# A change to a kernel

A Trainium2 kernel in Tile for eight cores. Each change is traced through the code before it is run; then its result is given, and at the end why.

## The inputs

From the reference program:

~~~python
kernel_name = 'mk_xattn_ffn_d1_seqx_r2_340537'
~~~

The reference program's inputs, by name, type and shape, before any split over the cores:

~~~text
x: bfloat16 [8, 512, 2048]
ctx_4096: bfloat16 [8, 512, 2048]
L0_ffn_W: bfloat16 [2048, 2048]
L0_ffn_bias: bfloat16 [2048]
L0_ffn_A: bfloat16 [16, 16, 2048]
L0_ffn_Bf: bfloat16 [16, 2048, 16]
L0_ffn_coeffs: bfloat16 [16]
L0_ffn_scales: bfloat16 [16]
~~~

## The kernel

This version passes the check below.

~~~python
import numpy as np
import concourse.bass as bass
import concourse.tile as tile
from concourse import mybir
from concourse.libnrt import (
    PhysicalAddress,
    get_dma_mask_from_physical,
    logical_to_physical_core_id,
)
BF = mybir.dt.bfloat16
FH = mybir.dt.float16
F32 = mybir.dt.float32
OP = mybir.AluOpType
ACT = mybir.ActivationFunctionType
ENG = mybir.EngineType
GROUPS = [list(range(8))]
P = 128
CORES = ("core_a", "core_b", "hbm")
def input_shard_spec():
    return {
        "x": (CORES, None, None),
        "ctx_4096": (CORES, None, None),
        "L0_ffn_W": (CORES, None),
        "L0_ffn_Bf": (None, CORES, None),
    }
def _bases():
    s = 1 / np.sqrt(512.0)
    ks = np.concatenate([[256], np.arange(1, 256)])[None, :]
    cyc, odd = 2 * np.pi * ks / 512, 2 * np.pi * (2 * np.arange(256)[None, :] + 1) / 1024
    j = np.arange(256)[:, None]
    h = np.where(j == 0, 0.5, 1.0)
    FC, FS, NC, NS = (s * f(w * (j - 255.5)) for w in (cyc, odd) for f in (np.cos, np.sin))
    KC, KS, KN, KM = (s * f(w * j) * h for w in (cyc, odd) for f in (np.cos, np.sin))
    FC[:, 0] = 0
    KS[:, 0] = 0
    dc = np.zeros((256, 128))
    dc[:, 0] = h[:, 0] / 1024
    last = np.zeros((128, 128))
    last[0, 0] = 0.5
    wr = np.where(ks.T == 256, 1.0, 2.0)
    t = np.arange(256)[None, :] + 0.5
    IC, IS = wr * np.cos(cyc.T * t), -wr * np.sin(cyc.T * t)
    IC[0] = 0
    HC, HS = np.cos(odd.T * t), -np.sin(odd.T * t)
    fold = lambda m: m.reshape(2, 128, -1).transpose(1, 0, 2).reshape(128, -1)
    fwd = np.concatenate([fold(m) for m in (FC, FS, KC, KS, dc)] + [last] + [fold(m) for m in (KN, KM, NC, NS)], 1)
    inv = np.concatenate([fold(m) for m in (IC, IS, IC / 2, IS / 2, HC, HS)], 1)
    eye = np.eye(128)
    eyes = np.concatenate([eye, eye, eye, -eye], 1)
    return (a.astype(np.float16) for a in (fwd, inv, eyes))
def kernel(tc, ins, outs):
    nc = tc.nc
    x, ctx = ins["x"], ins["ctx_4096"]
    W, A, Bf = ins["L0_ffn_W"], ins["L0_ffn_A"], ins["L0_ffn_Bf"]
    out = outs[0]
    fwd_np, inv_np, eyes_np = _bases()
    fwd_d = nc.inline_tensor(fwd_np, name="fwd_basis")
    inv_d = nc.inline_tensor(inv_np, name="inv_basis")
    eyes_d = nc.inline_tensor(eyes_np, name="eyes")
    NFW = fwd_np.shape[1]
    flip_d = nc.dram_tensor("flip", [256, 2048], FH)
    land = nc.dram_tensor("land", [4, 2, 8, P, 1024], BF)
    from contextlib import ExitStack
    with ExitStack() as es:
        pool = lambda name, bufs=1, **k: es.enter_context(tc.sbuf_pool(name=name, bufs=bufs, **k))
        const = pool("const")
        keep = pool("keep")
        small = pool("small", 4)
        mid = pool("mid")
        dbl = pool("dbl", 2)
        tri = pool("tri", 3)
        ps = es.enter_context(tc.psum_pool(name="ps", bufs=2))
        xt = keep.tile([P, 4, 2048], BF, name="xt")
        x2 = xt[:].bitcast(FH)
        wall = keep.tile([P, 8, 16, 256], FH, name="wall")
        wmine = keep.tile([P, 16, 256], FH, name="wmine")
        fwd = const.tile([P, NFW], FH, name="fwd")
        inv = const.tile([P, 6, 2, 256], FH, name="inv")
        eyes = const.tile([P, 512], FH, name="eyes")
        vl = const.tile([P, 2048], BF, name="vl")
        eyeb = const.tile([P, P], BF, name="eyeb")
        bt = const.tile([P, 2, 256], FH, name="bt")
        eps = const.tile([P, 1], F32, name="eps")
        junk = const.tile([P, 1], F32, name="junk")
        avg = const.tile([P, P], FH, name="avg")
        mrow = const.tile([P, 256], FH, name="mrow")
        xi = const.tile([P, 2], mybir.dt.int32, name="xi")
        ki = const.tile([P, 2, 4], mybir.dt.int32, name="ki")
        ones = const.tile([1, P], FH, name="ones")
        yi = const.tile([P, 2], mybir.dt.int32, name="yi")
        mv1 = const.tile([P, 4, 2], F32, name="mv1")
        rs1 = const.tile([P, 4], F32, name="rs1")
        mr1 = const.tile([P, 4], F32, name="mr1")
        wa = wall[:, 0:2].rearrange("p a j o -> p (a j o)").bitcast(BF).rearrange("p (i d) -> p i d", i=4)
        jk = wall[:, 2, 0:8].rearrange("p j o -> p (j o)")
        tt, ts = nc.vector.tensor_tensor, nc.vector.tensor_scalar
        at = bass.IndirectOffsetOnAxis
        nc.vector.memset(eps[:], 1e-5)
        nc.vector.memset(avg[:], -1 / 2048.0)
        nc.vector.memset(ones[:], 1.0)
        nc.scalar.activation(junk[:], eps[:], ACT.Sqrt)
        nc.gpsimd.iota(xi[:], pattern=[[-P, 2]], base=511, channel_multiplier=-1)
        for j in range(2):
            nc.sync.dma_start(out=xt[:, j, :], in_=x[0, j * P : (j + 1) * P, :])
            nc.gpsimd.indirect_dma_start(out=xt[:, 2 + j, :], out_offset=None, in_=x[0], in_offset=at(ap=xi[:, j : j + 1], axis=0))
        nc.gpsimd.iota(ki[:], pattern=[[-P * 4, 2], [1, 4]], base=1020, channel_multiplier=-4)
        nc.gpsimd.iota(yi[:], pattern=[[-P, 2]], base=255, channel_multiplier=-1)
        kts = []
        def load_ctx(c):
            kt = dbl.tile([P, 4, 512], BF, name="kt")
            nc.sync.dma_start(out=kt[:, 0:2, :], in_=ctx[0, 255:511, c * 512 : (c + 1) * 512].rearrange("(j p) f -> p j f", p=P))
            for j in range(2):
                nc.gpsimd.indirect_dma_start(
                    out=kt[:, 2 + j, :],
                    out_offset=None,
                    in_=ctx[0].rearrange("r (c f) -> (r c) f", c=4),
                    in_offset=at(ap=ki[:, j, c : c + 1], axis=0),
                )
            kts.append(kt)
        nc.sync.dma_start(out=vl[:], in_=ctx[0, 511, :].partition_broadcast(P))
        load_ctx(0)
        nc.sync.dma_start(out=fwd[:, 0:2432], in_=fwd_d[:, 0:2432])
        nc.sync.dma_start(out=inv[:], in_=inv_d[:, :].rearrange("p (m t f) -> p m t f", m=6, t=2))
        load_ctx(1)
        nc.sync.dma_start(out=fwd[:, 2432:NFW], in_=fwd_d[:, 2432:NFW])
        nc.sync.dma_start(out=eyes[:], in_=eyes_d[:, :])
        bfl = small.tile([P, 2, 256], BF, name="bfl", bufs=1)
        cw = small.tile([P, 2, 2], BF, name="cw", bufs=1)
        wv = small.tile([P, 2], F32, name="wv", bufs=1)
        nc.sync.dma_start(out=wa[:, 0:2, :], in_=W[:, :].rearrange("(h p) d -> p h d", p=P))
        for h in range(2):
            nc.sync.dma_start(
                out=bfl[:, h, :].rearrange("p (e r) -> p e r", e=16),
                in_=Bf[:, h * P : (h + 1) * P, :].rearrange("e o r -> o e r"),
            )
            for i, nm in enumerate(("L0_ffn_coeffs", "L0_ffn_scales")):
                src = ins[nm][h * 8 : (h + 1) * 8].unsqueeze(1).unsqueeze(2).to_broadcast([8, 16, 1])
                nc.sync.dma_start(out=cw[:, h, i : i + 1], in_=src)
        nc.sync.dma_start(out=wa[:, 2:4, :], in_=A[:, :, :].rearrange("e r d -> (e r) d").rearrange("(h p) d -> p h d", p=P))
        FC, FS, KC, KS, KN, KM, NC, NS = range(8)
        fb = lambda m, t, f: fwd[:, m * 512 + (m >= 4) * 384 + t * 256 + f * P :][:, 0:P]
        IC, IS, GC, GS, HC, HS = range(6)
        vl2 = vl[:].bitcast(FH)
        def dft(dst, m, src, extra=()):
            pt = ps.tile([P, 2, 512], F32, name="dftps", tag="a")
            for f in range(2):
                mms = [(fb(m, t, f), src[:, t, :]) for t in range(2)] + (list(extra) if f == 0 else [])
                for i, (a, b) in enumerate(mms):
                    nc.tensor.matmul(pt[:, f, :], lhsT=a, rhs=b, start=(i == 0), stop=(i == len(mms) - 1))
            nc.scalar.copy(dst, pt[:])
        KF, K, QF, Q, S = ([None] * 4 for _ in range(5))
        def k_fold(c, eng):
            cs = slice(c * 512, (c + 1) * 512)
            kt = kts[c]
            nc.scalar.mul(vl2[:, cs], vl[:, cs], 2.0)
            ke, ko = mid.tile([P, 2, 512], FH, name="ke"), kt[:, 0:2, :].bitcast(FH)
            KF[c] = ke, ko
            eng.tensor_tensor(out=ke[:], in0=kt[:, 0:2, :], in1=kt[:, 2:4, :], op=OP.add)
            eng.tensor_tensor(out=ke[:], in0=ke[:], in1=vl2[:, cs].unsqueeze(1).to_broadcast([P, 2, 512]), op=OP.subtract)
            eng.tensor_tensor(out=ko, in0=kt[:, 0:2, :], in1=kt[:, 2:4, :], op=OP.subtract)
        def k_cyc(c):
            ke, ko = KF[c]
            K[c] = kc, ks = tri.tile([P, 4, 512], FH, name="kc"), tri.tile([P, 4, 512], FH, name="ks")
            dft(kc[:, 0:2], KC, ke)
            const_part = [(fwd[:, 2048 + t * P : 2176 + t * P], ke[:, t, :]) for t in range(2)]
            const_part.append((fwd[0:1, 2304:2432], vl2[0:1, c * 512 : (c + 1) * 512]))
            dft(ks[:, 0:2], KS, ko, const_part)
        def k_odd(c):
            (ke, ko), (kc, ks) = KF[c], K[c]
            dft(kc[:, 2:4], KN, ke)
            dft(ks[:, 2:4], KM, ko)
        def q_fold(c, eng, norm=None):
            cs = slice(c * 512, (c + 1) * 512)
            xn = mid.tile([P, 4, 512], FH, name="xn")
            qe = mid.tile([P, 2, 512], FH, name="qe")
            QF[c] = qe, xn[:, 0:2, :]
            for j in range(4):
                if norm is nc.scalar:
                    nc.scalar.activation(xn[:, j, :], xt[:, j, cs], ACT.Identity, bias=mr1[:, j : j + 1], scale=rs1[:, j : j + 1])
                else:
                    ts(out=xn[:, j, :], in0=xt[:, j, cs], scalar1=mv1[:, j, 0:1], scalar2=rs1[:, j : j + 1], op0=OP.subtract, op1=OP.mult)
            eng.tensor_tensor(out=qe[:], in0=xn[:, 0:2, :], in1=xn[:, 2:4, :], op=OP.add)
            eng.tensor_tensor(out=xn[:, 0:2, :], in0=xn[:, 0:2, :], in1=xn[:, 2:4, :], op=OP.subtract)
        def q_dft(c):
            qe, qo = QF[c]
            Q[c] = qc, qs = mid.tile([P, 2, 512], FH, name="qc"), mid.tile([P, 2, 512], FH, name="qs")
            dft(qc[:], FC, qe)
            dft(qs[:], FS, qo)
        def cross(c):
            (qc, qs), (kc, ks) = Q[c], K[c]
            S[c] = s = mid.tile([P, 2, 2, 512], FH, name="S")
            tt(out=s[:, 0], in0=qc[:], in1=kc[:, 0:2], op=OP.mult)
            tt(out=s[:, 1], in0=qc[:], in1=ks[:, 0:2], op=OP.mult)
            tt(out=qc[:], in0=qs[:], in1=ks[:, 0:2], op=OP.mult)
            tt(out=s[:, 0], in0=s[:, 0], in1=qc[:], op=OP.add)
            tt(out=qs[:], in0=qs[:], in1=kc[:, 0:2], op=OP.mult)
            tt(out=s[:, 1], in0=s[:, 1], in1=qs[:], op=OP.subtract)
        scs = {}
        def corr(c, ct):
            cp = ps.tile([P, 2, 256], F32, name="cp", tag="corr")
            for m in range(2):
                for f in range(2):
                    nc.tensor.matmul(cp[:, m, :], lhsT=S[c][:, m, f, ct * P : (ct + 1) * P], rhs=inv[:, IC + m, f, :], start=(f == 0), stop=(f == 1))
            eo = dbl.tile([P, 2, 256], F32, name="eo")
            nc.scalar.copy(eo[:], cp[:])
            sc = dbl.tile([P, 2, 257], F32, name="sc")
            scs[c, ct] = sc
            flat = sc[:].rearrange("p a b -> p (a b)")
            pool_tt = nc.gpsimd.tensor_tensor
            pool_tt(out=flat[:, 1:256], in0=eo[:, 0, 0:255], in1=eo[:, 1, 0:255], op=OP.add)
            pool_tt(out=flat[:, 257:512], in0=eo[:, 0, 1:256], in1=eo[:, 1, 1:256], op=OP.subtract)
            pool_tt(out=flat[:, 512:513], in0=eo[:, 0, 255:256], in1=eo[:, 1, 255:256], op=OP.add)
            pool_tt(out=flat[:, 0:1], in0=eo[:, 0, 0:1], in1=eo[:, 1, 0:1], op=OP.subtract)
        wns = {}
        def top(c, ct):
            sc = scs[c, ct]
            rest = mid.tile([P, 2, 256], F32, name="rest")
            cp = sc[:, :, 0:256]
            m8 = small.tile([P, 8], F32, name="m8")
            n8 = small.tile([P, 8], F32, name="n8")
            nm = small.tile([P, 2], F32, name="nm")
            ex = tri.tile([P, 2, 256], FH, name="ex")
            nc.vector.max(out=m8[:], in_=cp)
            ts(out=nm[:, 0:1], in0=m8[:, 0:1], scalar1=-1.0, scalar2=None, op0=OP.mult)
            nc.scalar.activation(ex[:], cp, ACT.Exp, bias=nm[:, 0:1], scale=1.0)
            nc.vector.match_replace(out=rest[:], in_to_replace=m8[:], in_values=cp, imm_value=-3.0e38)
            nc.vector.max(out=n8[:], in_=rest[:])
            nc.vector.scalar_tensor_tensor(out=ex[:], in0=cp, scalar=n8[:, 3:4], in1=ex[:], op0=OP.is_ge, op1=OP.mult, accum_out=nm[:, 1:2])
            nc.vector.reciprocal(nm[:, 1:2], nm[:, 1:2])
            wns[c, ct] = ex, nm
        def top_scale(c, ct):
            ex, nm = wns[c, ct]
            nc.scalar.mul(ex[:], ex[:], nm[:, 1:2])
        WF = [None] * 4
        def w_fold(c, ct):
            if ct == 0:
                WF[c] = mid.tile([P, 4, 512], FH, name="wf")
            wn = wns[c, ct][0]
            wp = ps.tile([P, 4, P], F32, name="wp", tag="corr")
            for t in range(2):
                o2 = wp[:, 2 * t : 2 * t + 2, :]
                for h in range(2):
                    nc.tensor.matmul(o2, lhsT=wn[:, h, t * P : (t + 1) * P], rhs=eyes[:, h * 256 : (h + 1) * 256], start=(h == 0), stop=(h == 1))
            nc.scalar.copy(WF[c][:, :, ct * P : (ct + 1) * P], wp[:])
        WS = [None] * 4
        def w_dft(c):
            wfr = WF[c][:].rearrange("p (t e) c -> p e t c", e=2)
            WS[c] = wc, ws = mid.tile([P, 4, 512], FH, name="wc"), mid.tile([P, 4, 512], FH, name="ws")
            dft(wc[:, 0:2], FC, wfr[:, 0])
            dft(ws[:, 0:2], FS, wfr[:, 1])
            dft(wc[:, 2:4], NC, wfr[:, 0])
            dft(ws[:, 2:4], NS, wfr[:, 1])
        PR = [None] * 4
        def conv_mul(c):
            (kc, ks), (wc, ws) = K[c], WS[c]
            pr = mid.tile([P, 4, 512], FH, name="pr")
            PR[c] = pr, kc
            for h in (slice(0, 2), slice(2, 4)):
                tt(out=pr[:, h], in0=kc[:, h], in1=wc[:, h], op=OP.mult)
                tt(out=kc[:, h], in0=kc[:, h], in1=ws[:, h], op=OP.mult)
                tt(out=wc[:, h], in0=ks[:, h], in1=wc[:, h], op=OP.mult)
                tt(out=ws[:, h], in0=ks[:, h], in1=ws[:, h], op=OP.mult)
                tt(out=kc[:, h], in0=kc[:, h], in1=wc[:, h], op=OP.subtract)
                tt(out=pr[:, h], in0=pr[:, h], in1=ws[:, h], op=OP.add)
        cvs, evs, uvs = {}, {}, {}
        def conv(c, i):
            t, o = divmod(i, 2)
            re, im = PR[c]
            cv = cvs[c, i] = ps.tile([P, 512], F32, name="cv", tag="conv")
            g, h = ((GC, re), (HS, im)) if o == 0 else ((HC, re), (GS, im))
            mms = [(inv[:, m, f, t * P : (t + 1) * P], src[:, f + (2 if m >= HC else 0), :]) for m, src in (g, h) for f in range(2)]
            if o == 0:
                mms.insert(0, (ones[:], K[c][1][0:1, 0, :]))
            for k, (a, b) in enumerate(mms):
                nc.tensor.matmul(cv[:], lhsT=a, rhs=b, start=(k == 0), stop=(k == len(mms) - 1))
        def conv_out(c, i, eng=None):
            t, o = divmod(i, 2)
            if o == 0:
                evs[c, t] = mid.tile([P, 2, 512], FH, name="ev")
            ev = evs[c, t]
            nc.scalar.copy(ev[:, o, :], cvs[c, i][:])
            if o == 1:
                eng = eng or nc.gpsimd
                uv = uvs[c, t] = mid.tile([P, 2, 512], FH, name="uv")
                eng.tensor_tensor(out=uv[:, 0, :], in0=ev[:, 0, :], in1=ev[:, 1, :], op=OP.add)
                eng.tensor_tensor(out=uv[:, 1, :], in0=ev[:, 0, :], in1=ev[:, 1, :], op=OP.subtract)
        def residual(c, t):
            both = slice(t, t + 3, 2)
            cs = slice(c * 512, (c + 1) * 512)
            tt(out=x2[:, both, cs], in0=uvs[c, t][:], in1=xt[:, both, cs], op=OP.add)
        def w_small():
            tt(out=wv[:], in0=cw[:, :, 0], in1=cw[:, :, 1], op=OP.mult)
            for g in range(2):
                pt = ps.tile([P, 2, P], BF, name="pt", tag="conv")
                for h in range(2):
                    nc.tensor.transpose(pt[:, h, :], bfl[:, h, g * P : (g + 1) * P], eyeb[:])
                ts(out=bt[:, g, :].rearrange("p (h q) -> p h q", h=2), in0=pt[:], scalar1=wv[:, g : g + 1], scalar2=None, op0=OP.mult)
        def w_eff(j):
            pw = ps.tile([P, 2, 256], F32, name="pw", tag="conv")
            for k in range(2):
                ds = slice((j + k) * P, (j + k + 1) * P)
                for g in range(2):
                    nc.tensor.matmul(pw[:, k, :], lhsT=wa[:, 2 + g, ds], rhs=bt[:, g, :], start=(g == 0), stop=False)
                for h in range(2):
                    nc.tensor.matmul(pw[:, k, h * P : (h + 1) * P], lhsT=wa[:, h, ds], rhs=eyes[:, 0:P], start=False, stop=(h == 1))
            nc.scalar.copy(wmine[:, j : j + 2, :], pw[:])
        def w_centre():
            pm = ps.tile([P, 256], F32, name="pm", tag="conv")
            for j in range(16):
                nc.tensor.matmul(pm[:], lhsT=avg[:], rhs=wmine[:, j, :], start=(j == 0), stop=(j == 15))
            nc.scalar.copy(mrow[:], pm[:])
            for j in range(0, 16, 4):
                nc.gpsimd.tensor_tensor(out=wmine[:, j : j + 4, :], in0=wmine[:, j : j + 4, :], in1=mrow[:].unsqueeze(1).to_broadcast([P, 4, 256]), op=OP.add)
        def w_gather():
            with tc.collective(replica_groups=GROUPS, shared_outs=[wall[:]], sems=1) as cc:
                inc = cc.remote_dma_broadcast_einops(
                    wall[:].rearrange("p r j o -> p r (j o)"),
                    wmine[:].rearrange("p j o -> p (j o)"),
                    remote_sem=cc.sems[0],
                    repeat="R p f -> S p R f",
                )
                cc.wait_inc(cc.sems[0], inc, acquire=[wall[:]])
        order = ExitStack()
        order.enter_context(tc.manual_schedule(engines={ENG.PE, ENG.Activation, ENG.DVE}))
        sm = small.tile([P, 2], F32, name="sm")
        nc.scalar.activation(jk, xt[:, 2, :], ACT.Square, accum_out=sm[:, 1:2])
        nc.scalar.activation(jk, xt[:, 2, :], ACT.Identity, accum_out=sm[:, 0:1])
        for j in (0, 1, 3):
            st = small.tile([P, 4, 6], F32, name="st")
            for c in range(4):
                nc.vector.bn_stats(out=st[:, c, :], in_=xt[:, j, c * 512 : (c + 1) * 512])
            nc.vector.bn_aggr(out=mv1[:, j, :], in_=st[:])
        k_fold(0, nc.vector)
        ts(out=sm[:], in0=sm[:], scalar1=1 / 2048.0, scalar2=None, op0=OP.mult)
        nc.vector.tensor_copy(mv1[:, 2, 0:1], sm[:, 0:1])
        tt(out=mv1[:, 2, 1:2], in0=sm[:, 0:1], in1=sm[:, 0:1], op=OP.mult)
        tt(out=mv1[:, 2, 1:2], in0=sm[:, 1:2], in1=mv1[:, 2, 1:2], op=OP.subtract)
        nc.scalar.activation(rs1[:], mv1[:, :, 1], ACT.Sqrt, bias=eps[:], scale=1.0)
        nc.scalar.activation(junk[:], rs1[:, 0:1], ACT.Exp, scale=0.0)
        nc.vector.reciprocal(rs1[:], rs1[:])
        nc.vector.scalar_tensor_tensor(out=mr1[:], in0=mv1[:, :, 0], scalar=-1.0, in1=rs1[:], op0=OP.mult, op1=OP.mult)
        q_fold(0, nc.vector)
        k_cyc(0)
        q_dft(0)
        k_odd(0)
        q_fold(1, nc.vector)
        k_fold(1, nc.vector)
        cross(0)
        k_cyc(1)
        nc.vector.tensor_copy(eyeb[:], eyes[:, 0:P])
        corr(0, 0)
        corr(0, 1)
        load_ctx(2)
        for c in range(4):
            for i in range(4):
                if c > 0 and i > 0:
                    conv_out(c - 1, i - 1)
                if i < 2:
                    corr(c, i + 2)
                if i == 1 and c < 2:
                    k_fold(c + 2, nc.gpsimd)
                    q_fold(c + 2, nc.vector, nc.scalar)
                top(c, i)
                if i > 0:
                    w_fold(c, i - 1)
                if c > 0:
                    conv(c - 1, i)
                elif i == 0:
                    k_odd(1)
                elif i == 1:
                    q_dft(1)
                    load_ctx(3)
                    w_small()
                else:
                    for j in range(4):
                        w_eff(8 * i - 16 + 2 * j)
                top_scale(c, i)
            if c > 0:
                conv_out(c - 1, 3)
                residual(c - 1, 0)
            w_fold(c, 3)
            if c == 3:
                nc.scalar.activation(junk[:], wns[3, 3][1][:, 1:2], ACT.Sqrt)
            w_dft(c)
            if c < 3:
                cross(c + 1)
            if c > 0:
                residual(c - 1, 1)
            conv_mul(c)
            if c == 0:
                w_centre()
                w_gather()
            if c < 2:
                k_cyc(c + 2)
            if c < 3:
                corr(c + 1, 0)
            if c < 2:
                k_odd(c + 2)
            if c < 3:
                corr(c + 1, 1)
            if c < 2:
                q_dft(c + 2)
        bias = vl
        nc.sync.dma_start(out=bias[:], in_=ins["L0_ffn_bias"][:].partition_broadcast(P))
        xT = lambda l: wmine[:, (l % 2) * 8 : (l % 2) * 8 + 8, :].rearrange("p a (b q) -> p (a b) q", b=2)
        def transp(l, j0, n):
            tp = ps.tile([P, n, P], FH, name="tp", tag="corr")
            for j in range(n):
                nc.tensor.transpose(tp[:, j, :], x2[:, l, (j0 + j) * P : (j0 + j + 1) * P], eyes[:, 0:P])
            nc.scalar.copy(xT(l)[:, j0 : j0 + n, :], tp[:])
        def ffn(fp, l, o0, js):
            for o in range(0, fp.shape[1]):
                for j in js:
                    nc.tensor.matmul(
                        fp[:, o, :].rearrange("p (r o) -> p r o", o=256),
                        lhsT=xT(l)[:, j, :],
                        rhs=wall[:, (o0 + o * 512) // 256 : (o0 + o * 512) // 256 + 2, j, :],
                        start=(j == 0),
                        stop=(j == 15),
                    )
        def rstd2(l):
            mv = small.tile([P, 4], F32, name="mv2")
            st = small.tile([P, 4, 6], F32, name="st")
            for c in range(4):
                nc.vector.bn_stats(out=st[:, c, :], in_=x2[:, l, c * 512 : (c + 1) * 512])
            nc.vector.bn_aggr(out=mv[:, 0:2], in_=st[:])
            nc.scalar.activation(mv[:, 3:4], mv[:, 1:2], ACT.Sqrt, bias=eps[:], scale=1.0)
            nc.vector.reciprocal(mv[:, 3:4], mv[:, 3:4])
            return mv
        def add_bias(l):
            nc.gpsimd.tensor_tensor(out=x2[:, l, :], in0=x2[:, l, :], in1=bias[:], op=OP.add)
        def finish_cols(cc, fp, mv, l, o0, n, sem):
            ob = mid.tile([P, 2048], BF, name="ob", tag=("wc", "ws")[o0 // 1024])
            os_ = slice(o0, o0 + n)
            nc.vector.scalar_tensor_tensor(out=ob[:, 0:n], in0=fp.rearrange("p a b -> p (a b)")[:, 0:n], scalar=mv[:, 3:4], in1=x2[:, l, os_], op0=OP.mult, op1=OP.add)
            ls = slice(l * P, (l + 1) * P)
            ld = land[l, o0 // 1024]
            for arm in tc.SwitchCoreId([ENG.Pool, ENG.SP], n=128):
                r = arm.logical % 8
                base = arm.logical - r
                phys = lambda q: logical_to_physical_core_id(base + q, arm.node_id_4, trn_type="TRN2")
                if r == 0:
                    if l == 0 and o0 == 0:
                        cc.wait_entry_barrier(synchronizes=[land[:]])
                    tot = sum(bin(get_dma_mask_from_physical(phys(q), arm.pa.phys)).count("1") for q in range(1, 8))
                    nc.sync.dma_start(out=out[0, ls, os_], in_=ob[:, 0:n])
                    cc.wait_inc(sem, tot, acquire=[ld])
                    for q in range(1, 8):
                        nc.sync.dma_start(out=out[q, ls, os_], in_=ld[q])
                else:
                    dp = PhysicalAddress.from_phys(phys(0), node_id=arm.node_id_4)
                    cc.remote_dma(
                        ld[r],
                        ob[:, 0:n],
                        remote_sem=sem,
                        pid=dp.pnc,
                        routing_id=dp.rid,
                        dma_engine_mask=get_dma_mask_from_physical(arm.pa.phys, dp.phys),
                    )
        with tc.collective(replica_groups=GROUPS, shared_outs=[land[:]], sems=8) as cc:
            fps = [ps.tile([P, 2, 512], F32, name="fp", tag="a") for _ in range(2)]
            transp(0, 0, 8)
            transp(0, 8, 4)
            ffn(fps[0], 0, 0, range(12))
            transp(1, 0, 8)
            transp(1, 8, 4)
            ffn(fps[1], 0, 1024, range(12))
            conv(3, 0)
            conv_out(3, 0)
            conv(3, 1)
            conv_out(3, 1, nc.vector)
            residual(3, 0)
            conv(3, 2)
            conv_out(3, 2)
            transp(0, 12, 4)
            conv(3, 3)
            conv_out(3, 3, nc.vector)
            residual(3, 1)
            mv = rstd2(0)
            add_bias(0)
            nc.sync.dma_start(out=flip_d[:, :].rearrange("(t p) d -> p t d", p=P), in_=x2[:, 2:4, :])
            for j in range(2):
                nc.gpsimd.indirect_dma_start(out=x2[:, 2 + j, :], out_offset=None, in_=flip_d[:, :], in_offset=at(ap=yi[:, j : j + 1], axis=0))
            ffn(fps[0], 0, 0, range(12, 16))
            transp(1, 12, 4)
            finish_cols(cc, fps[0][:], mv, 0, 0, 1024, cc.sems[0])
            ffn(fps[1], 0, 1024, range(12, 16))
            finish_cols(cc, fps[1][:], mv, 0, 1024, 1024, cc.sems[1])
            for l in range(1, 4):
                mv = rstd2(l)
                add_bias(l)
                for oh in range(2):
                    if oh == 1 and l < 3:
                        transp(l + 1, 0, 8)
                        transp(l + 1, 8, 8)
                    fp = ps.tile([P, 2, 512], F32, name="fp", tag="a")
                    ffn(fp, l, oh * 1024, range(16))
                    finish_cols(cc, fp[:], mv, l, oh * 1024, 1024, cc.sems[l * 2 + oh])
        order.close()
~~~

## The check

Each version is built for the chip and then run in the instruction-level simulator with its race detector on. The run must end, and the outputs must be finite and agree with the reference within bounds. A version can fail by a data race, a semaphore race, a deadlock, NaN or inf, wrong values, a read of memory that it has not written, or a refusal by the build. The simulator fills memory that was never written with NaN and refuses most reads of bytes that still belong to an earlier tile. Tile gives a tile its slot at its first write; tiles of one tag take their slots in the order in which the code first writes them, while other ready work may be reordered; a deadlock over slots is found when the kernel is built. The race detector takes semaphore waits and drains, with what follows from them, as order. Queue order serves between TensorE's matmuls and transposes, except in the row-tile case below; on another engine it does not order a compute instruction's write after an earlier compute instruction's read, whatever the distance. It also counts as data races, when nothing orders them, two engines on one PSUM bank and 32-partition quadrant, reads included; two matmuls from different row tiles of one tiling mode into one bank and quadrant; and two Pool instructions in which different Q7 cores both read or both write the same 16 partitions, the cores being counted from each operand's start partition. A wait on an engine's compute instruction covers its earlier compute instructions. Most reads of SBUF or PSUM bytes last written under another tensor's name are refused, padding included.

## Change 1, to the kernel above

~~~diff
--- before.py
+++ after.py
@@ -69,6 +69,7 @@
         mid = pool("mid")
         dbl = pool("dbl", 2)
         tri = pool("tri", 3)
+        quad = pool("quad", 4)
         ps = es.enter_context(tc.psum_pool(name="ps", bufs=2))
         xt = keep.tile([P, 4, 2048], BF, name="xt")
         x2 = xt[:].bitcast(FH)
@@ -90,7 +91,6 @@
         yi = const.tile([P, 2], mybir.dt.int32, name="yi")
         mv1 = const.tile([P, 4, 2], F32, name="mv1")
         rs1 = const.tile([P, 4], F32, name="rs1")
-        mr1 = const.tile([P, 4], F32, name="mr1")
         wa = wall[:, 0:2].rearrange("p a j o -> p (a j o)").bitcast(BF).rearrange("p (i d) -> p i d", i=4)
         jk = wall[:, 2, 0:8].rearrange("p j o -> p (j o)")
         tt, ts = nc.vector.tensor_tensor, nc.vector.tensor_scalar
@@ -116,27 +116,29 @@
                     in_=ctx[0].rearrange("r (c f) -> (r c) f", c=4),
                     in_offset=at(ap=ki[:, j, c : c + 1], axis=0),
                 )
+            nc.sync.dma_start(out=vl[:, c * 512 : (c + 1) * 512], in_=ctx[0, 511, c * 512 : (c + 1) * 512].partition_broadcast(P))
             kts.append(kt)
-        nc.sync.dma_start(out=vl[:], in_=ctx[0, 511, :].partition_broadcast(P))
         load_ctx(0)
-        nc.sync.dma_start(out=fwd[:, 0:2432], in_=fwd_d[:, 0:2432])
-        nc.sync.dma_start(out=inv[:], in_=inv_d[:, :].rearrange("p (m t f) -> p m t f", m=6, t=2))
+        nc.gpsimd.dma_start(out=fwd[:, 0:2432], in_=fwd_d[:, 0:2432])
+        nc.gpsimd.dma_start(out=inv[:, 0:2], in_=inv_d[:, 0:1024].rearrange("p (m t f) -> p m t f", m=2, t=2))
         load_ctx(1)
-        nc.sync.dma_start(out=fwd[:, 2432:NFW], in_=fwd_d[:, 2432:NFW])
-        nc.sync.dma_start(out=eyes[:], in_=eyes_d[:, :])
+        nc.gpsimd.dma_start(out=fwd[:, 2432:NFW], in_=fwd_d[:, 2432:NFW])
         bfl = small.tile([P, 2, 256], BF, name="bfl", bufs=1)
         cw = small.tile([P, 2, 2], BF, name="cw", bufs=1)
         wv = small.tile([P, 2], F32, name="wv", bufs=1)
-        nc.sync.dma_start(out=wa[:, 0:2, :], in_=W[:, :].rearrange("(h p) d -> p h d", p=P))
-        for h in range(2):
-            nc.sync.dma_start(
-                out=bfl[:, h, :].rearrange("p (e r) -> p e r", e=16),
-                in_=Bf[:, h * P : (h + 1) * P, :].rearrange("e o r -> o e r"),
-            )
-            for i, nm in enumerate(("L0_ffn_coeffs", "L0_ffn_scales")):
-                src = ins[nm][h * 8 : (h + 1) * 8].unsqueeze(1).unsqueeze(2).to_broadcast([8, 16, 1])
-                nc.sync.dma_start(out=cw[:, h, i : i + 1], in_=src)
-        nc.sync.dma_start(out=wa[:, 2:4, :], in_=A[:, :, :].rearrange("e r d -> (e r) d").rearrange("(h p) d -> p h d", p=P))
+        def load_weights():
+            nc.scalar.dma_start(out=eyes[:], in_=eyes_d[:, :])
+            nc.scalar.dma_start(out=wa[:, 0:2, :], in_=W[:, :].rearrange("(h p) d -> p h d", p=P))
+            for h in range(2):
+                nc.scalar.dma_start(
+                    out=bfl[:, h, :].rearrange("p (e r) -> p e r", e=16),
+                    in_=Bf[:, h * P : (h + 1) * P, :].rearrange("e o r -> o e r"),
+                )
+                for i, nm in enumerate(("L0_ffn_coeffs", "L0_ffn_scales")):
+                    src = ins[nm][h * 8 : (h + 1) * 8].unsqueeze(1).unsqueeze(2).to_broadcast([8, 16, 1])
+                    nc.scalar.dma_start(out=cw[:, h, i : i + 1], in_=src)
+            nc.scalar.dma_start(out=wa[:, 2:4, :], in_=A[:, :, :].rearrange("e r d -> (e r) d").rearrange("(h p) d -> p h d", p=P))
+            nc.scalar.dma_start(out=inv[:, 2:6], in_=inv_d[:, 1024:3072].rearrange("p (m t f) -> p m t f", m=4, t=2))
         FC, FS, KC, KS, KN, KM, NC, NS = range(8)
         fb = lambda m, t, f: fwd[:, m * 512 + (m >= 4) * 384 + t * 256 + f * P :][:, 0:P]
         IC, IS, GC, GS, HC, HS = range(6)
@@ -149,15 +151,19 @@
                     nc.tensor.matmul(pt[:, f, :], lhsT=a, rhs=b, start=(i == 0), stop=(i == len(mms) - 1))
             nc.scalar.copy(dst, pt[:])
         KF, K, QF, Q, S = ([None] * 4 for _ in range(5))
-        def k_fold(c, eng):
+        def k_fold(c, eng, parts=range(3)):
             cs = slice(c * 512, (c + 1) * 512)
             kt = kts[c]
-            nc.scalar.mul(vl2[:, cs], vl[:, cs], 2.0)
-            ke, ko = mid.tile([P, 2, 512], FH, name="ke"), kt[:, 0:2, :].bitcast(FH)
-            KF[c] = ke, ko
-            eng.tensor_tensor(out=ke[:], in0=kt[:, 0:2, :], in1=kt[:, 2:4, :], op=OP.add)
-            eng.tensor_tensor(out=ke[:], in0=ke[:], in1=vl2[:, cs].unsqueeze(1).to_broadcast([P, 2, 512]), op=OP.subtract)
-            eng.tensor_tensor(out=ko, in0=kt[:, 0:2, :], in1=kt[:, 2:4, :], op=OP.subtract)
+            if 0 in parts:
+                nc.scalar.mul(vl2[:, cs], vl[:, cs], 2.0)
+                KF[c] = mid.tile([P, 2, 512], FH, name="ke"), kt[:, 0:2, :].bitcast(FH)
+            ke, ko = KF[c]
+            if 0 in parts:
+                eng.tensor_tensor(out=ke[:], in0=kt[:, 0:2, :], in1=kt[:, 2:4, :], op=OP.add)
+            if 1 in parts:
+                eng.tensor_tensor(out=ko, in0=kt[:, 0:2, :], in1=kt[:, 2:4, :], op=OP.subtract)
+            if 2 in parts:
+                eng.tensor_tensor(out=ke[:], in0=ke[:], in1=vl2[:, cs].unsqueeze(1).to_broadcast([P, 2, 512]), op=OP.subtract)
         def k_cyc(c):
             ke, ko = KF[c]
             K[c] = kc, ks = tri.tile([P, 4, 512], FH, name="kc"), tri.tile([P, 4, 512], FH, name="ks")
@@ -169,18 +175,15 @@
             (ke, ko), (kc, ks) = KF[c], K[c]
             dft(kc[:, 2:4], KN, ke)
             dft(ks[:, 2:4], KM, ko)
-        def q_fold(c, eng, norm=None):
+        def q_fold(c):
             cs = slice(c * 512, (c + 1) * 512)
             xn = mid.tile([P, 4, 512], FH, name="xn")
             qe = mid.tile([P, 2, 512], FH, name="qe")
             QF[c] = qe, xn[:, 0:2, :]
             for j in range(4):
-                if norm is nc.scalar:
-                    nc.scalar.activation(xn[:, j, :], xt[:, j, cs], ACT.Identity, bias=mr1[:, j : j + 1], scale=rs1[:, j : j + 1])
-                else:
-                    ts(out=xn[:, j, :], in0=xt[:, j, cs], scalar1=mv1[:, j, 0:1], scalar2=rs1[:, j : j + 1], op0=OP.subtract, op1=OP.mult)
-            eng.tensor_tensor(out=qe[:], in0=xn[:, 0:2, :], in1=xn[:, 2:4, :], op=OP.add)
-            eng.tensor_tensor(out=xn[:, 0:2, :], in0=xn[:, 0:2, :], in1=xn[:, 2:4, :], op=OP.subtract)
+                ts(out=xn[:, j, :], in0=xt[:, j, cs], scalar1=mv1[:, j, 0:1], scalar2=rs1[:, j : j + 1], op0=OP.subtract, op1=OP.mult)
+            tt(out=qe[:], in0=xn[:, 0:2, :], in1=xn[:, 2:4, :], op=OP.add)
+            tt(out=xn[:, 0:2, :], in0=xn[:, 0:2, :], in1=xn[:, 2:4, :], op=OP.subtract)
         def q_dft(c):
             qe, qo = QF[c]
             Q[c] = qc, qs = mid.tile([P, 2, 512], FH, name="qc"), mid.tile([P, 2, 512], FH, name="qs")
@@ -192,8 +195,8 @@
             tt(out=s[:, 0], in0=qc[:], in1=kc[:, 0:2], op=OP.mult)
             tt(out=s[:, 1], in0=qc[:], in1=ks[:, 0:2], op=OP.mult)
             tt(out=qc[:], in0=qs[:], in1=ks[:, 0:2], op=OP.mult)
+            tt(out=qs[:], in0=qs[:], in1=kc[:, 0:2], op=OP.mult)
             tt(out=s[:, 0], in0=s[:, 0], in1=qc[:], op=OP.add)
-            tt(out=qs[:], in0=qs[:], in1=kc[:, 0:2], op=OP.mult)
             tt(out=s[:, 1], in0=s[:, 1], in1=qs[:], op=OP.subtract)
         scs = {}
         def corr(c, ct):
@@ -203,7 +206,7 @@
                     nc.tensor.matmul(cp[:, m, :], lhsT=S[c][:, m, f, ct * P : (ct + 1) * P], rhs=inv[:, IC + m, f, :], start=(f == 0), stop=(f == 1))
             eo = dbl.tile([P, 2, 256], F32, name="eo")
             nc.scalar.copy(eo[:], cp[:])
-            sc = dbl.tile([P, 2, 257], F32, name="sc")
+            sc = quad.tile([P, 2, 257], F32, name="sc")
             scs[c, ct] = sc
             flat = sc[:].rearrange("p a b -> p (a b)")
             pool_tt = nc.gpsimd.tensor_tensor
@@ -212,22 +215,28 @@
             pool_tt(out=flat[:, 512:513], in0=eo[:, 0, 255:256], in1=eo[:, 1, 255:256], op=OP.add)
             pool_tt(out=flat[:, 0:1], in0=eo[:, 0, 0:1], in1=eo[:, 1, 0:1], op=OP.subtract)
         wns = {}
-        def top(c, ct):
-            sc = scs[c, ct]
-            rest = mid.tile([P, 2, 256], F32, name="rest")
-            cp = sc[:, :, 0:256]
-            m8 = small.tile([P, 8], F32, name="m8")
-            n8 = small.tile([P, 8], F32, name="n8")
-            nm = small.tile([P, 2], F32, name="nm")
-            ex = tri.tile([P, 2, 256], FH, name="ex")
-            nc.vector.max(out=m8[:], in_=cp)
-            ts(out=nm[:, 0:1], in0=m8[:, 0:1], scalar1=-1.0, scalar2=None, op0=OP.mult)
-            nc.scalar.activation(ex[:], cp, ACT.Exp, bias=nm[:, 0:1], scale=1.0)
-            nc.vector.match_replace(out=rest[:], in_to_replace=m8[:], in_values=cp, imm_value=-3.0e38)
-            nc.vector.max(out=n8[:], in_=rest[:])
-            nc.vector.scalar_tensor_tensor(out=ex[:], in0=cp, scalar=n8[:, 3:4], in1=ex[:], op0=OP.is_ge, op1=OP.mult, accum_out=nm[:, 1:2])
-            nc.vector.reciprocal(nm[:, 1:2], nm[:, 1:2])
-            wns[c, ct] = ex, nm
+        def top(c, cts):
+            ws = []
+            for ct in cts:
+                m8, n8 = small.tile([P, 8], F32, name="m8"), small.tile([P, 8], F32, name="n8")
+                nm = small.tile([P, 2], F32, name="nm")
+                ex = quad.tile([P, 2, 256], FH, name="ex")
+                rest = dbl.tile([P, 2, 256], F32, name="rest")
+                wns[c, ct] = ex, nm
+                ws.append((scs[c, ct][:, :, 0:256], m8, n8, nm, ex, rest))
+            for cp, m8, n8, nm, ex, rest in ws:
+                nc.vector.max(out=m8[:], in_=cp)
+            for cp, m8, n8, nm, ex, rest in ws:
+                ts(out=nm[:, 0:1], in0=m8[:, 0:1], scalar1=-1.0, scalar2=None, op0=OP.mult)
+                nc.scalar.activation(ex[:], cp, ACT.Exp, bias=nm[:, 0:1], scale=1.0)
+            for cp, m8, n8, nm, ex, rest in ws:
+                nc.vector.match_replace(out=rest[:], in_to_replace=m8[:], in_values=cp, imm_value=-3.0e38)
+            for cp, m8, n8, nm, ex, rest in ws:
+                nc.vector.max(out=n8[:], in_=rest[:])
+            for cp, m8, n8, nm, ex, rest in ws:
+                nc.vector.scalar_tensor_tensor(out=ex[:], in0=cp, scalar=n8[:, 3:4], in1=ex[:], op0=OP.is_ge, op1=OP.mult, accum_out=nm[:, 1:2])
+            for cp, m8, n8, nm, ex, rest in ws:
+                nc.vector.reciprocal(nm[:, 1:2], nm[:, 1:2])
         def top_scale(c, ct):
             ex, nm = wns[c, ct]
             nc.scalar.mul(ex[:], ex[:], nm[:, 1:2])
@@ -255,7 +264,7 @@
             (kc, ks), (wc, ws) = K[c], WS[c]
             pr = mid.tile([P, 4, 512], FH, name="pr")
             PR[c] = pr, kc
-            for h in (slice(0, 2), slice(2, 4)):
+            for h in (slice(0, 4),) if c < 3 else (slice(0, 2), slice(2, 4)):
                 tt(out=pr[:, h], in0=kc[:, h], in1=wc[:, h], op=OP.mult)
                 tt(out=kc[:, h], in0=kc[:, h], in1=ws[:, h], op=OP.mult)
                 tt(out=wc[:, h], in0=ks[:, h], in1=wc[:, h], op=OP.mult)
@@ -284,10 +293,10 @@
                 uv = uvs[c, t] = mid.tile([P, 2, 512], FH, name="uv")
                 eng.tensor_tensor(out=uv[:, 0, :], in0=ev[:, 0, :], in1=ev[:, 1, :], op=OP.add)
                 eng.tensor_tensor(out=uv[:, 1, :], in0=ev[:, 0, :], in1=ev[:, 1, :], op=OP.subtract)
-        def residual(c, t):
+        def residual(c, t, eng):
             both = slice(t, t + 3, 2)
             cs = slice(c * 512, (c + 1) * 512)
-            tt(out=x2[:, both, cs], in0=uvs[c, t][:], in1=xt[:, both, cs], op=OP.add)
+            eng.tensor_tensor(out=x2[:, both, cs], in0=uvs[c, t][:], in1=xt[:, both, cs], op=OP.add)
         def w_small():
             tt(out=wv[:], in0=cw[:, :, 0], in1=cw[:, :, 1], op=OP.mult)
             for g in range(2):
@@ -310,40 +319,46 @@
                 nc.tensor.matmul(pm[:], lhsT=avg[:], rhs=wmine[:, j, :], start=(j == 0), stop=(j == 15))
             nc.scalar.copy(mrow[:], pm[:])
             for j in range(0, 16, 4):
-                nc.gpsimd.tensor_tensor(out=wmine[:, j : j + 4, :], in0=wmine[:, j : j + 4, :], in1=mrow[:].unsqueeze(1).to_broadcast([P, 4, 256]), op=OP.add)
+                tt(out=wmine[:, j : j + 4, :], in0=wmine[:, j : j + 4, :], in1=mrow[:].unsqueeze(1).to_broadcast([P, 4, 256]), op=OP.add)
+        gathers = ExitStack()
         def w_gather():
-            with tc.collective(replica_groups=GROUPS, shared_outs=[wall[:]], sems=1) as cc:
-                inc = cc.remote_dma_broadcast_einops(
-                    wall[:].rearrange("p r j o -> p r (j o)"),
-                    wmine[:].rearrange("p j o -> p (j o)"),
-                    remote_sem=cc.sems[0],
-                    repeat="R p f -> S p R f",
-                )
-                cc.wait_inc(cc.sems[0], inc, acquire=[wall[:]])
+            cc = gathers.enter_context(tc.collective(replica_groups=GROUPS, shared_outs=[wall[:]], sems=1))
+            inc = cc.remote_dma_broadcast_einops(
+                wall[:].rearrange("p r j o -> p r (j o)"),
+                wmine[:].rearrange("p j o -> p (j o)"),
+                remote_sem=cc.sems[0],
+                repeat="R p f -> S p R f",
+            )
+            return lambda: cc.wait_inc(cc.sems[0], inc, acquire=[wall[:]])
         order = ExitStack()
+        pool_order = ExitStack()
         order.enter_context(tc.manual_schedule(engines={ENG.PE, ENG.Activation, ENG.DVE}))
+        pool_order.enter_context(tc.manual_schedule(engines={ENG.Pool}))
         sm = small.tile([P, 2], F32, name="sm")
         nc.scalar.activation(jk, xt[:, 2, :], ACT.Square, accum_out=sm[:, 1:2])
         nc.scalar.activation(jk, xt[:, 2, :], ACT.Identity, accum_out=sm[:, 0:1])
+        load_weights()
         for j in (0, 1, 3):
             st = small.tile([P, 4, 6], F32, name="st")
             for c in range(4):
                 nc.vector.bn_stats(out=st[:, c, :], in_=xt[:, j, c * 512 : (c + 1) * 512])
             nc.vector.bn_aggr(out=mv1[:, j, :], in_=st[:])
-        k_fold(0, nc.vector)
         ts(out=sm[:], in0=sm[:], scalar1=1 / 2048.0, scalar2=None, op0=OP.mult)
         nc.vector.tensor_copy(mv1[:, 2, 0:1], sm[:, 0:1])
         tt(out=mv1[:, 2, 1:2], in0=sm[:, 0:1], in1=sm[:, 0:1], op=OP.mult)
         tt(out=mv1[:, 2, 1:2], in0=sm[:, 1:2], in1=mv1[:, 2, 1:2], op=OP.subtract)
         nc.scalar.activation(rs1[:], mv1[:, :, 1], ACT.Sqrt, bias=eps[:], scale=1.0)
         nc.scalar.activation(junk[:], rs1[:, 0:1], ACT.Exp, scale=0.0)
+        k_fold(0, nc.vector)
         nc.vector.reciprocal(rs1[:], rs1[:])
-        nc.vector.scalar_tensor_tensor(out=mr1[:], in0=mv1[:, :, 0], scalar=-1.0, in1=rs1[:], op0=OP.mult, op1=OP.mult)
-        q_fold(0, nc.vector)
+        q_fold(0)
+        warm = ps.tile([P, 512], F32, name="warm", tag="conv")
+        for i in range(24):
+            nc.tensor.matmul(warm[:], lhsT=avg[:], rhs=xt[:, i // 12, (i % 4) * 512 : (i % 4 + 1) * 512], start=True, stop=True)
         k_cyc(0)
         q_dft(0)
+        q_fold(1)
         k_odd(0)
-        q_fold(1, nc.vector)
         k_fold(1, nc.vector)
         cross(0)
         k_cyc(1)
@@ -352,54 +367,63 @@
         corr(0, 1)
         load_ctx(2)
         for c in range(4):
-            for i in range(4):
-                if c > 0 and i > 0:
-                    conv_out(c - 1, i - 1)
-                if i < 2:
-                    corr(c, i + 2)
-                if i == 1 and c < 2:
-                    k_fold(c + 2, nc.gpsimd)
-                    q_fold(c + 2, nc.vector, nc.scalar)
-                top(c, i)
-                if i > 0:
-                    w_fold(c, i - 1)
+            corr(c, 2)
+            corr(c, 3)
+            if c < 2:
+                k_fold(c + 2, nc.gpsimd, [0])
+            top(c, (0, 1))
+            for i in range(2):
                 if c > 0:
                     conv(c - 1, i)
+                    conv_out(c - 1, i)
                 elif i == 0:
                     k_odd(1)
-                elif i == 1:
+                    load_ctx(3)
+                else:
                     q_dft(1)
-                    load_ctx(3)
                     w_small()
+                top_scale(c, i)
+            if c < 2:
+                k_fold(c + 2, nc.gpsimd, [1, 2])
+            top(c, (2, 3))
+            for i in range(2):
+                w_fold(c, i)
+            for i in range(2, 4):
+                if c > 0:
+                    if i == 3:
+                        residual(c - 1, 0, nc.gpsimd)
+                    conv(c - 1, i)
+                    conv_out(c - 1, i)
                 else:
                     for j in range(4):
                         w_eff(8 * i - 16 + 2 * j)
                 top_scale(c, i)
-            if c > 0:
-                conv_out(c - 1, 3)
-                residual(c - 1, 0)
-            w_fold(c, 3)
+            for i in range(2, 4):
+                w_fold(c, i)
             if c == 3:
                 nc.scalar.activation(junk[:], wns[3, 3][1][:, 1:2], ACT.Sqrt)
             w_dft(c)
             if c < 3:
                 cross(c + 1)
-            if c > 0:
-                residual(c - 1, 1)
-            conv_mul(c)
+            if c < 2:
+                q_fold(c + 2)
             if c == 0:
                 w_centre()
-                w_gather()
+                gathered = w_gather()
             if c < 2:
                 k_cyc(c + 2)
+            conv_mul(c)
             if c < 3:
                 corr(c + 1, 0)
+                corr(c + 1, 1)
+            if c > 0:
+                residual(c - 1, 1, nc.gpsimd)
             if c < 2:
                 k_odd(c + 2)
-            if c < 3:
-                corr(c + 1, 1)
-            if c < 2:
                 q_dft(c + 2)
+        pool_order.close()
+        gathered()
+        gathers.close()
         bias = vl
         nc.sync.dma_start(out=bias[:], in_=ins["L0_ffn_bias"][:].partition_broadcast(P))
         xT = lambda l: wmine[:, (l % 2) * 8 : (l % 2) * 8 + 8, :].rearrange("p a (b q) -> p (a b) q", b=2)
@@ -469,13 +493,13 @@
             conv_out(3, 0)
             conv(3, 1)
             conv_out(3, 1, nc.vector)
-            residual(3, 0)
+            residual(3, 0, nc.vector)
             conv(3, 2)
             conv_out(3, 2)
             transp(0, 12, 4)
             conv(3, 3)
             conv_out(3, 3, nc.vector)
-            residual(3, 1)
+            residual(3, 1, nc.vector)
             mv = rstd2(0)
             add_bias(0)
             nc.sync.dma_start(out=flip_d[:, :].rearrange("(t p) d -> p t d", p=P), in_=x2[:, 2:4, :])
~~~

### Trace

1. The diff, hunk by hunk.
- New pool `quad` (4 slots); `mr1` goes.
- `load_ctx` loads its own 512 columns of `vl`. `fwd` and `inv[:, 0:2]` load on the Pool queue; `eyes`, `wa`, `bfl`, `cw` and `inv[:, 2:6]` on the ACT queue in `load_weights`.
- `k_fold` is split into parts 0, 1, 2; `q_fold` becomes all DVE; `cross` swaps two ops.
- `sc` and `ex` move to `quad`; `rest` moves to `dbl`; `top` takes two tiles at a time.
- `conv_mul` takes all four planes at once for c < 3; `residual` takes an engine.
- `w_centre` adds on DVE; `w_gather` defers its wait and keeps its collective open.
- Pool gets a manual order of its own; the prologue is reordered; 24 `warm` matmuls use PSUM tag `conv`.
- The main loop is rearranged, with `residual` on Pool, then `pool_order.close()`, `gathered()`, `gathers.close()`.

2. Space. `keep` holds 16384 + 65536 + 8192 = 90112. `const`: `fwd` 4480 columns = 8960, `inv` 6144, `eyes` 1024, `vl` 4096, `bt` 1024, `mrow` 512, `eyeb`, `avg` and `ones` 256 each, and small ones, about 22.8k. `mid`: `ke`, `qe`, `qc`, `qs`, `ev`, `uv` at 2048 and `xn`, `S`, `wf`, `wc`, `ws`, `pr` at 4096 give 36864. `dbl`: `kt` 8192, `eo` 4096, `rest` 4096. `tri`: 24576. `quad`: 4 × 2080 + 4 × 1024 = 12416. `small`: under 3k. The sum is about 206k against about 212,800. It fits with over 6k left. PSUM tags stay `a` 4, `corr` 2, `conv` 2 banks: eight.

3. Are all constants still written before use? `inv` has 6·2·256 = 3072 columns; 0:1024 feeds m = 0, 1 and 1024:3072 feeds m = 2..5. `corr` reads `IC + m`, i.e. 0 and 1; `conv` reads 2..5. `eyes` is written by `load_weights()`, traced before `tensor_copy(eyeb[:], eyes[:, 0:P])`, the first read. `wa` lies in `wall[:, 0:2]` and `jk` in `wall[:, 2]`, so these do not overlap. The copies do not cast, so either DGE may issue them. Closed.

4. `vl` by chunk. `load_ctx(c)` writes columns c·512 onward; `k_fold(c)` part 0 doubles them in place through `vl2`; part 2 and row 0 in `k_cyc(c)` read them. For c = 2, `load_ctx(2)` precedes the loop; for c = 3, `load_ctx(3)` at c = 0 precedes `k_fold(3, ...)` at c = 1. Each chunk has its writer.

5. `warm`: `avg` is fp16 and `xt` bf16. `w_eff` already pairs `wa` (bf16) with `bt` (fp16), in the passing kernel. Output is 512 fp32, one bank; i//12 is 0 or 1 and the columns end at 2048. All `start=True`, nothing accumulates, nobody reads it. Its slot frees after the 24th matmul; `pt` and `pw` follow.

6. Prologue order. DVE: statistics, then `k_fold(0)`, then `reciprocal(rs1)`. Part 2 of `k_fold(0)` needs the ACT `mul`, which stands behind `Sqrt` and the `Exp` on `junk`; those need `mv1`, finished earlier on DVE. No cycle. `q_fold(1)` needs `xn` back from `q_dft(0)`, which precedes `k_odd(0)` on PE; `k_fold(1)` needs `ke` back from `k_odd(0)`. PE never waits there on those later DVE ops.

7. Can Pool's fixed order lock at c = 0? `k_fold(2, nc.gpsimd, [0])` first writes the single `ke` slot, while `k_odd(1)`, later in the code, still reads the old `ke`. Pool: four `corr` groups (the last two just before), `load_ctx(2)` between, then this add. PE: `corr(0,2)`, `corr(0,3)`, `k_odd(1)`. ACT before `k_odd(1)`'s copies: the two `eo` copies, the `vl2` mul, two `Exp`. These need `sc(0,0)`, `sc(0,1)` and `eo` slots, all from Pool instructions ahead of the add. So `k_odd(1)` runs, `ke` frees, and Pool moves. The two manual orders name different engines; nothing printed makes Pool's order bind PE's. The base kernel has the same inversion: `corr(c, 2)` writes a third `sc` of two before `top(c, 0)`.

8. `load_ctx(3)` then sits on Pool behind that add and needs `kt(1)`, last read by `k_odd(1)`. `load_ctx(2)` needs `kt(0)`, last read by `k_odd(0)`. Parts 1 and 2 of chunk 2 follow; `k_cyc(2)` on PE comes only after `w_dft(0)`. For c = 1, `ke(2)` was read by `k_odd(2)` at the end of c = 0. Part 1 overwrites half of `kt` after part 0 has read it; the tile dependency covers it.

9. `top` slots. At c = 0, `sc` 0..3 fill four slots; `corr(1,0)` reuses `sc(0,0)` after `top(0, (0,1))`. `ex(1,0)` reuses `ex(0,0)`, last read by `w_fold(0,0)`, earlier on PE. `nm` and `m8` take four slots; `nm(0,0)` is last read by `top_scale(0,0)`. The two `rest` tiles each end at their `max`. At c = 3 `junk` reads `wns[3,3]`, still held. `w_fold(c,0)` follows `top_scale(c,0)` in the code.

10. `ev` and `uv`, one slot each. At c = 1 Pool runs `corr(1,2)`, `corr(1,3)`, `k_fold(3)` part 0, `uv(0,0)`, parts 1 and 2, `residual(0,0)`, then `uv(0,1)`. `residual(0,0)` stands before `conv_out(0,3)`, so `uv` is free when needed. ACT's copy for `conv_out(0,2)` waits for `uv(0,0)` on Pool, which needs only copies 0 and 1. `residual(0,1)` follows the next `corr` pair and precedes the next `uv`. At c = 3 `residual(2,1)` precedes the DVE `uv(3,0)`.

11. `residual` on Pool touches only SBUF, elementwise in place with 2-byte types on both sides. Chunk c−1 of `xt` was read by `q_fold(c-1)` before; `q_fold(c+2)` reads other columns.

12. `kc`/`ks`: three slots. `k_cyc(2)` takes the third. `k_cyc(3)` at c = 1 needs the first, whose last readers are `conv(0, 0..3)`, already issued in that trip. Moving `k_cyc` ahead of `conv_mul(1)` adds no dependency. `pr(1)` likewise follows `conv(0,3)`. The four-plane `conv_mul` performs the same six products and sums. The swapped `cross` ops write `qs` and `s[:, 0]`, read by neither other. `S` for `cross(c+1)` frees after `corr(c,3)`.

13. `w_centre` on DVE waits for `mrow` on ACT, which waits for the PE sum; neither needs DVE's later `conv_mul(0)`. Values are unchanged.

14. The open gather. Does any instruction touch `wall` between `w_gather()` and `gathered()`? `wa` is last read by `w_eff`, `jk` is dead, `ffn` comes after `gathered()`. `wmine` is next written by `transp`, after it too. All cores run the same sequence, so the entry signals meet. The second collective opens after `gathers.close()`. The builder's view of a collective exit after `pool_order.close()` is not printed; the final collective also holds unrelated work inside.

15. Names: no `mr1` or `norm` remains; every `residual` call passes an engine; `gathered` is bound at c = 0.

16. Weighing. No fault was found. The riskiest new access is Pool's early write of `ke` for chunk 2 under a fixed Pool order, closed by `k_odd(1)` depending only on earlier Pool work. Left over is the builder's treatment of the overlapping contexts. The forecast is that the version passes.

Verdict before the run: it passes the check (chance of passing: 80 in 100).

### Result

The version passed the check.

## Why change 1 passed

A near version deadlocked:

~~~text
concourse.bass_interp.DeadlockException: Deadlock detected!
Tile uv_865 (needed by I-866, InstTensorTensor from kernel.py::294) is waiting for a slot of tag 'uv' (without tag= or offset=, a tile's tag is its name) of pool 'mid' (bufs=1); all of that tag's slots are held by uv_807.
Tile eo_1003 (needed by I-1004, InstTensorCopy from kernel.py::208) is waiting for a slot of tag 'eo' (without tag= or offset=, a tile's tag is its name) of pool 'dbl' (bufs=2); all of that tag's slots are held by eo_952, eo_964.
If the tiles on a line above must be live at the same time, raise bufs= for their tag or give some of them another tag.
[cut]
~~~

From that version to this one:

~~~diff
--- before.py
+++ after.py
@@ -391,4 +391,6 @@
             for i in range(2, 4):
                 if c > 0:
+                    if i == 3:
+                        residual(c - 1, 0, nc.gpsimd)
                     conv(c - 1, i)
                     conv_out(c - 1, i)
@@ -401,6 +403,4 @@
             if c == 3:
                 nc.scalar.activation(junk[:], wns[3, 3][1][:, 1:2], ACT.Sqrt)
-            if c > 0:
-                residual(c - 1, 0, nc.gpsimd)
             w_dft(c)
             if c < 3:
~~~

The place where this could most easily break is the single `uv` slot of pool `mid` (`bufs=1`) under Pool's new fixed order. `uv(c-1, 0)` is allocated in `conv_out(c - 1, 1)` and released only after `residual(c - 1, 0, nc.gpsimd)` reads it. `uv(c-1, 1)` is first written on Pool by `conv_out(c - 1, 3)`.

In this version `if i == 3: residual(c - 1, 0, nc.gpsimd)` stands before that `conv_out`, so Pool reads the first tile, the slot frees, and the second write can start.

The near version had the residual after the `junk` activation, behind the second `uv` write in Pool's order. Its message says `uv_865` waits for a slot held by `uv_807`: the release needed an instruction queued behind the waiter on the same engine. With Pool stopped, the later `corr` groups' adds cannot read their `eo` tiles, so `eo_1003` waiting on `eo_952` and `eo_964` is likely a consequence.

The rule comes from the message and the check's text: a slot is given at first write, and all of the tag's slots were held. The second residual, `residual(c - 1, 1, nc.gpsimd)`, precedes the next trip's `uv` write, or the DVE one at c = 3.

The trace in hindsight. The forecast was right. Step 10 decided it: `residual(0,0)` before `conv_out(0,3)`, so `uv` is free. Step 16 ranked "Pool's early write of `ke`" as the riskiest access, which is a judgement and not a false statement; the near version failed at the `uv` slot instead, which step 10 had closed. Step 7's "two `Exp`" ahead of `k_odd(1)`'s copies is right: the first `top_scale` comes only after them on ACT. Step 2 recounts to 206k within its rounding: `mid` 36864, `quad` 12416, `tri` 24576. Steps 7 and 14 left open how the builder treats two manual orders and the open collective; the pass settles both for the build and the simulator, not for a chip.

To carry over. When work is moved onto an engine with a fixed order and a one-slot tag is shared by successive tiles, check that the last reader of each tile, where it runs on that engine too, stands before the first write of the next in that engine's order.
